# A change to a kernel

A Trainium2 kernel in raw Bass. Each change is traced through the code before it is run; then its result is given, and at the end why.

## The inputs

The reference program's inputs, by name, type and shape:

~~~text
x: float32 [100000, 64]
src: int32 [25000]
dst: int32 [25000]
edge_attr_64: float32 [25000, 64]
L0_gnn_W1: float32 [64, 64]
L0_gnn_b1: float32 [64]
L0_gnn_W2: float32 [64, 64]
L0_gnn_b2: float32 [64]
L1_gnn_W1: float32 [64, 64]
L1_gnn_b1: float32 [64]
L1_gnn_gamma1: float32 [64]
L1_gnn_beta1: float32 [64]
L1_gnn_W2: float32 [64, 64]
L1_gnn_b2: float32 [64]
L1_gnn_gamma2: float32 [64]
L1_gnn_beta2: float32 [64]
L1_gnn_W3: float32 [64, 64]
L1_gnn_b3: float32 [64]
L1_gnn_gamma3: float32 [64]
L1_gnn_beta3: float32 [64]
~~~

## The kernel

This version passes the check below. Parts that the changes do not touch are left out, as marked.

~~~python
import concourse.bass as bass
from concourse import mybir
from contextlib import ExitStack
F32 = mybir.dt.float32
F16 = mybir.dt.float16
I32 = mybir.dt.int32
ACT = mybir.ActivationFunctionType
ALU = mybir.AluOpType
AX = mybir.AxisListType
P = 128
N, E, F = 100000, 25000, 64
HYPER = 3125
EPS = 1e-5
G = 16
CHUNK = P * G
NC = -(-N // CHUNK)
# ... lines 17 to 23 stand in the diff
DUMMY = NP
TILES = -(-E // P)
LANES = 7
STEPS = TILES // LANES
# ... lines 28 to 33 stand in the diff
ROWS2 = TILES - P
# ... lines 35 to 38 left out
HW = F + 1
def node_chunks(table, rows=NP):
    return table[0:rows, :].rearrange("(c p g) f -> c p (g f)", p=P, g=G)
def window_of(i, b):
    return i * (SLOTS // DEPTH) + b // DEPTH
def chunk_of(view, c):
    return view[bass.ds(c, 1), :, :].rearrange("a p n -> (a p) n")
class Net:
    def __init__(self, nc, ctx, args):
        self.nc, self.args = nc, args
        def sb(name, shape, dt=F32):
            return ctx.enter_context(nc.sbuf_tensor(name, shape, dt))
        def dram(name, shape, dt=F32):
            return nc.dram_tensor(name, shape, dt, kind="Internal").ap()
        self.x_copied = ctx.enter_context(nc.semaphore("x_copied"))
        self.zeroed = ctx.enter_context(nc.semaphore("zeroed"))
        self.passed = ctx.enter_context(nc.semaphore("passed"))
# ... lines 56 to 61 stand in the diff
        self.hyper1 = dram("hyper1_rows", (HROWS, HW))
        self.hyper2 = dram("hyper2_rows", (HROWS, HW))
        self.src_padded = dram("src_padded", (TILES, P), I32)
        self.dst_padded = dram("dst_padded", (TILES, P), I32)
        self.same_dst = dram("same_dst", (TILES, P, P))
        self.summed = dram("summed_rows", (STEPS, P, LANES * F))
# ... lines 68 to 70 left out
        self.src_idx = sb("src_idx", [P, TILES], I32)
# ... lines 72 to 76 left out
        self.dinv = sb("dinv", [P, COLS])
        self.far_share = sb("far_share", [P, COLS])
        self.ident = sb("ident", [P, P])
        self.before = sb("before", [P, P])
# ... lines 81 to 86 stand in the diff
        self.gcn_b = sb("gcn_b", [P, 3])
# ... lines 88 to 91 left out
def wait_alone(engine, sem, value, net):
    engine.wait_ge(sem, value)
    engine.sem_inc(net.passed, 1)
class Chain:
    def __init__(self, engine, sem, base=0):
        self.engine, self.sem, self.base, self.n = engine, sem, base, 0
    def __call__(self, instruction):
        self.n += 1
        instruction.then_inc(self.sem, 1)
        self.engine.wait_ge(self.sem, self.base + self.n)
def load_tables(net):
    nc, a = net.nc, net.args
    with ExitStack() as ctx:
        def sb(name, shape, dt=F32):
            return ctx.enter_context(nc.sbuf_tensor(f"load_{name}", shape, dt))
# ... lines 107 to 109 left out
        rows = {n: sb(f"{n}_rows", [P, 2, P], I32) for n in names}
# ... lines 111 to 128 left out
        padded, edges_in, rows_ready, cols_ready = sem("padded"), sem("edges_in"), sem("rows_ready"), sem("cols_ready")
        consts_ready, zero_ready = sem("consts_ready"), sem("zero_ready")
        weights_in, padded_out = sem("weights_in"), sem("padded_out")
        flags_ready, flags_out, dve_step, pool_step = sem("flags_ready"), sem("flags_out"), sem("dve_step"), sem("pool_step")
        with nc.Block() as block:
# ... lines 134 to 173 left out
            def _(pool):
                for name in names:
                    nc.gpsimd.memset(rows[name][:, :, :], PAD_NODE).then_inc(padded, 1)
                for w in net.gcn_w:
# ... lines 178 to 183 stand in the diff
                                        base=0, pattern=[[-1, P]], channel_multiplier=1).then_inc(consts_ready, 1)
# ... lines 185 to 201 left out
            def _(dve):
                step = Chain(dve, dve_step)
# ... lines 204 to 210 stand in the diff
                step(nc.vector.tensor_reduce(last_tile[:, 1:2], worse[:, :], AX.X, ALU.max))
# ... lines 212 to 229 left out
                step(nc.vector.tensor_tensor(reaches[:, :, :], chunk_end[:, :].rearrange("o (c a) -> o c a", a=1).broadcast_to([1, NC, WINDOWS]),
                                             lowest_all[:, :].rearrange("o (a m) -> o a m", a=1).broadcast_to([1, NC, WINDOWS]), ALU.is_gt))
                step(nc.vector.tensor_tensor(reaches[:, :, :], reaches[:, :, :], window_no[:, :, :], ALU.mult))
                step(nc.vector.tensor_reduce(n_windows[:, :], reaches[:, :, :], AX.X, ALU.max))
# ... lines 234 to 240 stand in the diff
                    nc.tensor.transpose(cols[name][:, P:TILES], rows_f[name][0:ROWS2, 1, :],
                                        net.ident[0:ROWS2, 0:ROWS2]).then_inc(cols_ready, 1)
# ... lines 243 to 247 left out
def count_nodes(net):
    nc = net.nc
    half = COLS // 2
    with ExitStack() as ctx:
        def sb(name, shape, dt=F32):
            return ctx.enter_context(nc.sbuf_tensor(f"count_{name}", shape, dt))
        def sem(name):
            return ctx.enter_context(nc.semaphore(f"count_{name}"))
# ... lines 256 to 264 left out
        same = [sb(f"same{i}", [P, LANES, P]) for i in range(2)]
# ... lines 266 to 276 left out
        light_hot, light_used, counted = sem("light_hot"), sem("light_used"), sem("counted")
# ... lines 278 to 280 left out
        dve_step, earlier_ready, earlier_used, degree_ready, root_ready = sem("dve_step"), sem("earlier_ready"), sem("earlier_used"), sem("degree_ready"), sem("root_ready")
        scalars_ready, scalars_out = sem("scalars_ready"), sem("scalars_out")
        dst_rows = net.dst_padded.rearrange("(i u) k -> i u k", u=LANES)
        same_dst = net.same_dst.rearrange("(i u) p k -> i p u k", u=LANES)
# ... lines 285 to 446 left out
        def sb(name, shape, dt=F32):
            return ctx.enter_context(nc.sbuf_tensor(f"h{stage}_{name}", shape, dt))
        src_i, to_i = sb("src_i", [P, LANES], I32), sb("to_i", [P, LANES], I32)
        got, work, scal = sb("got", [P, LANES, F]), sb("work", [P, LANES, F]), sb("scal", [P, LANES, 2])
        mean, scale = sb("mean", [P, LANES]), sb("scale", [P, LANES])
        msg, summed = sb("msg", [P, LANES, HW]), sb("summed", [P, LANES, HW])
        same = sb("same", [P, LANES, P])
        sums = ctx.enter_context(nc.psum_tensor(f"h{stage}_sums", [P, 512], F32))
        idx_ready, gathered, same_in, act_in, act_out, msg_ready, sums_ready, summed_ready, added = (sems[n][0] for n in
            ("h_idx_ready", "h_gathered", "h_same_in", "h_act_in", "h_act_out", "h_msg_ready", "h_sums_ready", "h_summed_ready", "h_added"))
        dve_step, scal_in = sems["h_dve_step"][stage], sems["h_scal_in"][0]
# ... lines 458 to 469 left out
            def _(sp):
                tiles = net.same_dst.rearrange("(i u) p k -> i p u k", u=LANES)
                loop, first = light_rounds(sp)
                with loop as i:
                    r = i + first
                    sp.wait_ge(sums_ready, r)
                    sp.dma_start(same[:, :, :], tiles[bass.ds(i, 1), :, :, :].rearrange("a p u k -> (a p) u k")).then_inc(same_in, 16)
# ... lines 477 to 526 left out
            def _(act):
                loop, first = light_rounds(act)
                with loop as i:
                    r = i + first
                    if stage == 0:
                        act.wait_ge(act_in, 2 * r + 1)
                        nc.scalar.activation(scale[:, :], scale[:, :], ACT.Sqrt, bias=net.eps[:, :], scale=1.0 / F).then_inc(act_out, 1)
                    act.wait_ge(act_in, 2 * r + 2)
                    nc.scalar.activation(msg[:, :, 0:F], work[:, :, :], ACT.Relu).then_inc(act_out, 1 + (stage == 1))
            @block.tensor
            def _(pe):
                loop, first = light_rounds(pe)
                with loop as i:
                    r = i + first
                    pe.wait_ge(msg_ready, r + 1)
                    pe.wait_ge(act_out, 2 * r + 2)
                    pe.wait_ge(same_in, 16 * r + 16)
                    for u in range(LANES):
                        last = nc.tensor.matmul(sums[:, u * HW:(u + 1) * HW], same[:, u, :], msg[:, u, :], start=True, stop=True)
                    last.then_inc(sums_ready, 1)
def hyperedges_to_nodes(net, stage, sems):
# ... lines 548 to 551 left out
    with ExitStack() as ctx:
        def sb(name, shape, dt=F32):
            return ctx.enter_context(nc.sbuf_tensor(f"n{stage}_{name}", shape, dt))
        from_i, src_i, to_i = (sb(n, [P, LANES], I32) for n in ("from_i", "src_i", "to_i"))
        src_row = sb("src_row", [P, LANES, P], I32)
        got, last_got, scal = sb("got", [P, LANES, HW]), sb("last_got", [P, HW]), sb("scal", [P, LANES, 2])
        inverse, mean, mean_t, summed = sb("inverse", [P, LANES]), sb("mean", [P, LANES, F]), sb("mean_t", [F, LANES * P]), sb("summed", [P, LANES * F])
        same, earlier = sb("same", [P, LANES, P]), sb("earlier", [P, LANES, P])
        n_earlier, row, dummy = sb("n_earlier", [P, LANES]), sb("row", [P, LANES]), sb("dummy", [P, 1])
        turned = ctx.enter_context(nc.psum_tensor(f"n{stage}_turned", [P, 1024], F32))
        product = ctx.enter_context(nc.psum_tensor(f"n{stage}_product", [P, 512], F32))
        last_in, idx_ready, to_ready, gathered, row_in, row_used = (sems[n][0] for n in
            ("n_last_in", "n_idx_ready", "n_to_ready", "n_gathered", "n_row_in", "n_row_used"))
        mean_ready, turned_ready, mean_t_ready, product_ready, summed_ready, added, scal_in = (sems[n][0] for n in
            ("n_mean_ready", "n_turned_ready", "n_mean_t_ready", "n_product_ready", "n_summed_ready", "n_added", "n_scal_in"))
        dve_step = sems["n_dve_step"][stage]
# ... lines 568 to 574 left out
        def over(t, width):
            return t.rearrange("p (u o) -> p u o", o=1).broadcast_to([P, LANES, width])
        with nc.Block() as block:
            @block.sync
            def _(sp):
                sp.dma_start(last_got[:, :], table[HYPER - 1:HYPER, :].broadcast_to([P, HW])).then_inc(last_in, 16)
                loop, first = light_rounds(sp)
                with loop as i:
                    r = i + first
                    sp.wait_ge(row_used, r)
                    sp.dma_start(src_row[:, :, :].rearrange("p u k -> p (u k)"),
                                 net.src_padded.rearrange("(s u) k -> s (u k)", u=LANES)[bass.ds(i, 1), :]
                                 .broadcast_to([P, LANES * P])).then_inc(row_in, 16)
# ... lines 588 to 650 left out
            def _(pe):
                def through_w(n, tiles, to_sum):
                    pe.wait_ge(mean_ready, n)
                    for u in range(tiles):
                        last = nc.tensor.matmul(turned[0:F, u * P:(u + 1) * P], mean[:, u, :], to_sum(u), start=True, stop=True)
                    last.then_inc(turned_ready, 1)
                    pe.wait_ge(mean_t_ready, n)
                    for u in range(tiles):
                        last = nc.tensor.matmul(product[:, u * F:(u + 1) * F], mean_t[:, u * P:(u + 1) * P],
                                                net.conv_w[stage][:, :], start=True, stop=True)
                    last.then_inc(product_ready, 1)
                loop, first = light_rounds(pe)
                through_w(first + (stage + 1), 1, lambda u: net.ident[:, :])
# ... lines 664 to 678 stand in the diff
        ticks(i, turn - 1)
    if spills:
# ... lines 681 to 684 left out
def wait_chunks(engine, sem, before, chunks):
    if not isinstance(chunks, int) or chunks > 0:
        engine.wait_ge(sem, chunks + before)
def slot_rounds(k):
    return NC // SLOTS + (k < NC % SLOTS)
def norm_nodes(net):
    nc = net.nc
    with ExitStack() as ctx:
        def sb(name, shape, dt=F32):
            return ctx.enter_context(nc.sbuf_tensor(f"ln_{name}", shape, dt))
        def sem(name):
            return ctx.enter_context(nc.semaphore(f"ln_{name}"))
# ... lines 697 to 702 left out
        mean, var, scale = ([sb(f"{n}{k}", [P, G]) for k in range(SLOTS)] for n in ("mean", "var", "scale"))
# ... lines 704 to 707 left out
        mean_ready, dev_ready, sq_ready, var_ready, root_ready, scale_ready, scaled_ready, h_ready = (
            sem(n) for n in ("mean_ready", "dev_ready", "sq_ready", "var_ready", "root_ready", "scale_ready", "scaled_ready", "h_ready"))
        dve_step, scale_step = sem("dve_step"), sem("scale_step")
        loaded, x_stored, y_stored = ([sem(f"{n}{k}") for k in range(SLOTS)] for n in ("loaded", "x_stored", "y_stored"))
        x1, y = node_chunks(net.x1), node_chunks(net.y)
# ... lines 713 to 728 left out
                def store(c, k, i, kept):
                    sp.wait_ge(x_ready, c + 1)
                    sp.dma_start(chunk_of(x1, c), flat(xt[k])).then_inc(x_stored[k], 16)
# ... lines 732 to 813 left out
def gather_edges(net, layer, sems):
    nc = net.nc
    with ExitStack() as ctx:
        def sb(name, shape, dt=F32):
            return ctx.enter_context(nc.sbuf_tensor(f"e{layer}_{name}", shape, dt))
        src_i = [sb(f"src_i{b}", [P, LANES], I32) for b in range(SLOTS)]
        same = [sb(f"same{b}", [P, LANES, P]) for b in range(SLOTS)]
        got = [sb(f"got{b}", [P, LANES, F]) for b in range(SLOTS)]
        summed = [sb(f"summed{b}", [P, LANES * F]) for b in range(SLOTS)]
        sums = [ctx.enter_context(nc.psum_tensor(f"e{layer}_sums{b}", [P, 512], F32)) for b in range(SLOTS)]
        src_ready, sums_ready, summed_ready, v_copied = (sems[n][0] for n in
            ("src_ready", "sums_ready", "summed_ready", "v_copied"))
        same_in, gathered, summed_out = sems["same_in"], sems["gathered"], sems["summed_out"]
        steps, rounds = layer * STEPS, layer * ROUNDS
        src_cols = net.src_idx[:, :].rearrange("p (m u q) -> p m u q", u=LANES, q=DEPTH)
        same_dst = net.same_dst.rearrange("(m u q) p k -> m q p u k", u=LANES, q=DEPTH)
        with nc.Block() as block:
# ... lines 831 to 847 left out
                def gather(b):
                    for u in range(LANES):
                        pool.indirect_dma_start(out=got[b][:, u, :], out_offset=None, in_=net.y[:, :],
                                                in_offset=bass.IndirectOffsetOnAxis(ap=src_i[b][:, u:u + 1], axis=0)
                                                ).then_inc(gathered[b], 16)
# ... lines 853 to 862 left out
                def take_src(i, b):
                    nc.vector.tensor_copy(src_i[b][:, :], src_cols[:, bass.ds(window_of(i, b), 1), :, b % DEPTH].rearrange("p a u -> p (a u)")
                                          ).then_inc(src_ready, 1)
# ... lines 866 to 878 left out
            def _(act):
                with act.Fori(0, ROUNDS) as i:
                    for b in range(SLOTS):
                        act.wait_ge(summed_ready, i * SLOTS + (steps + b + 1))
                        act.dma_start(chunk_of(net.summed, i * SLOTS + b), summed[b][:, :]).then_inc(summed_out[b], 16)
                for b in range(SLOTS):
                    act.wait_ge(summed_out[b], 16 * (rounds + ROUNDS))
            @block.tensor
            def _(pe):
                def sum_rows(b, i):
                    pe.wait_ge(same_in[b], 16 * (rounds + i) + 16)
                    pe.wait_ge(gathered[b], 16 * LANES * (rounds + i) + 16 * LANES)
                    for u in range(LANES):
                        last = nc.tensor.matmul(sums[b][:, u * F:(u + 1) * F], same[b][:, u, :], got[b][:, u, :],
                                                start=True, stop=True)
                    last.then_inc(sums_ready, 1)
                for b in range(SLOTS):
                    sum_rows(b, 0)
                with pe.Fori(1, ROUNDS) as i:
# ... lines 898 to 905 stand in the diff
        to_add = [sb(f"to_add{b}", [P, LANES, F]) for b in range(SLOTS)]
        dst_i = [sb(f"dst_i{b}", [P, LANES], I32) for b in range(SLOTS)]
# ... lines 908 to 926 stand in the diff
                def stage(i, b):
                    sp.dma_start(to_add[b][:, :, :].rearrange("p u f -> p (u f)"), chunk_of(net.summed, i * SLOTS + b)).then_inc(add_in[b], 16)
# ... lines 929 to 960 left out
            def _(dve):
                def scale(c, k, i, kept):
# ... lines 963 to 966 left out
                def count(c, k, i, kept):
                    for h in range(2):
                        dve.wait_ge(z_ready, 2 * c + (halves + h + 1))
                        unit = z_half(c, k, h, kept)
# ... lines 971 to 994 stand in the diff
                    wait_chunks(act, t_ready, halves, 2 * (c - (SLOTS - 1)))
                    n = act.value_load(net.windows[0:1, bass.ds(c, 1)], min_val=0, max_val=WINDOWS)
                    for u in range(LANES):
                        act.wait_ge(added[u], n * (16 * DEPTH) + 16 * steps)
                    act.dma_start(rows[k][:, :, :].rearrange("p g f -> p (g f)"), chunk_of(v, c)).then_inc(loaded[k], 16)
                def copy(c, k, i, kept):
                    wait_chunks(act, m_ready, halves, 2 * (c - 1))
# ... lines 1002 to 1035 stand in the diff
                                               op0=ALU.mult, op1=ALU.add).then_inc(moments_ready, 1)
                dve.wait_ge(mixed_ready, layer + 1)
# ... lines 1038 to 1040 left out
                dve.wait_ge(root_ready, layer + 1)
                step(nc.vector.reciprocal(root[:, :], root[:, :]))
                step(nc.vector.tensor_tensor(factor[:, :], root[:, :], net.gamma[:, layer:layer + 1], ALU.mult))
# ... lines 1044 to 1060 stand in the diff
        z_in = [sb(f"z_in{k}", [P, G * F]) for k in range(2)]
        normed = [sb(f"normed{k}", [P, G * F]) for k in range(2)]
        rows = [sb(f"rows{k}", [P, G, F]) for k in range(SLOTS)]
# ... lines 1064 to 1089 stand in the diff
                chunk_ticks(act, (norm, 0))
# ... lines 1091 to 1097 stand in the diff
                    t.then_inc(t_ready, 1)
                chunk_ticks(pe, (turn, 0))
            @block.vector
            def _(dve):
# ... lines 1102 to 1124 stand in the diff
                        cut = TAIL_P // 16 * 16
                        pool.dma_start(tail[0:cut, :], flat[0:cut, :]).then_inc(stored[k], 16)
# ... lines 1127 to 1133 stand in the diff
        def sems(names, n):
            return {name: [ctx.enter_context(nc.semaphore(f"{name}{k}")) for k in range(n)] for name in names}
        with nc.sbuf_tensor("zero", [P, 2512], F32) as net.zero:
# ... lines 1137 to 1146 left out
        stats = ctx.enter_context(nc.sbuf_tensor("stats", [P, 2 * NC, 6], F32))
        factor = ctx.enter_context(nc.sbuf_tensor("factor", [P, 1], F32))
        offset = ctx.enter_context(nc.sbuf_tensor("offset", [P, 1], F32))
        edge_sems = sems(("src_ready", "sums_ready", "summed_ready", "v_copied"), 1) | sems(("same_in", "gathered", "summed_out"), SLOTS)
# ... lines 1151 to 1164 stand in the diff
    import numpy as np
# ... lines 1166 to 1176 left out
~~~

## The check

Each version is built for the chip and then run in the instruction-level simulator with its race detector on. The run must end, and the outputs must be finite and agree with the reference within bounds. A version can fail by a data race, a semaphore race, a deadlock, NaN or inf, wrong values, a read of memory that it has not written, or a refusal by the build. The simulator fills memory that was never written with NaN and refuses most reads of bytes that still belong to an earlier tile.

## Change 1, to the kernel above

~~~diff
--- before.py
+++ after.py
@@ -17,7 +17,9 @@
 NP = NC * CHUNK
 SLOTS = 4
 KEPT = 36
+KEPT_G = 28
 LOAD_LEAD = 2
+GW = F + 1
 SPILLED = (-(-(NC - KEPT) // 2), (NC - KEPT) // 2)
 TAIL_P = (N - (NC - 1) * CHUNK) // G
 COLS = NC * G
@@ -28,6 +30,7 @@
 ROUNDS = STEPS // SLOTS
 DEPTH = 2
 WINDOWS = STEPS // DEPTH
+TURN_CHUNKS = NC // ROUNDS
 REACH = DEPTH - 1
 EP = TILES * P
 PAD_NODE = NP - 1
@@ -56,6 +59,7 @@
         self.x1 = dram("x1_rows", (NP + P, F))
         self.conv = dram("conv_rows", (NP + P, F))
         self.y = dram("y_rows", (NP, F))
+        self.g = dram("g_rows", (NP, GW))
         self.v = dram("v_rows", (NP + LANES * P, F))
         self.z = dram("z_units", (NC, P, G // 2 * P))
         self.node_scalars = dram("node_scalars", (NP, 2))
@@ -81,6 +85,7 @@
         self.pair_mean = sb("pair_mean", [P, P])
         self.part = sb("part", [P, 1])
         self.eps = sb("eps", [P, 1])
+        self.ones = sb("ones", [F, P])
         self.conv_w = [sb(f"conv_w{i}", [F, F]) for i in range(2)]
         self.conv_b = [sb(f"conv_b{i}", [P, F]) for i in range(2)]
         self.gcn_w = [sb(f"gcn_w{i}", [P, P]) for i in range(3)]
@@ -178,6 +183,7 @@
                     nc.gpsimd.memset(w[:, :], 0.0).then_inc(zero_ready, 1)
                 nc.gpsimd.memset(zero[:, :], 0.0).then_inc(zero_ready, 1)
                 nc.gpsimd.memset(net.eps[:, :], EPS).then_inc(consts_ready, 1)
+                nc.gpsimd.memset(net.ones[:, :], 1.0).then_inc(consts_ready, 1)
                 step = Chain(pool, pool_step)
                 step(nc.gpsimd.memset(net.ident[:, :], 0.0))
                 nc.gpsimd.affine_select(out=net.ident[:, :], in_=net.ident[:, :], compare_op=ALU.not_equal, fill=1.0,
@@ -204,7 +210,7 @@
                 dve.wait_ge(edges_in, 144)
                 for name in names:
                     nc.vector.tensor_copy(rows_f[name][:, :, :], rows[name][:, :, :]).then_inc(rows_ready, 1)
-                dve.wait_ge(consts_ready, 7)
+                dve.wait_ge(consts_ready, 8)
                 dve.wait_ge(rows_ready, 3)
                 step(nc.vector.tensor_tensor(rows_f["next"][:, :, :], rows_f["dst"][:, :, :], rows_f["next"][:, :, :], ALU.is_gt))
                 step(nc.vector.tensor_reduce(worse[:, :], rows_f["next"][:, :, :], AX.X, ALU.max))
@@ -234,7 +240,7 @@
                 step(nc.vector.tensor_copy(net.windows[:, :], n_windows[:, :]))
             @block.tensor
             def _(pe):
-                pe.wait_ge(consts_ready, 7)
+                pe.wait_ge(consts_ready, 8)
                 pe.wait_ge(rows_ready, 3)
                 for name in ("src", "dst"):
                     nc.tensor.transpose(cols[name][:, 0:P], rows_f[name][:, 0, :], net.ident[:, :]).then_inc(cols_ready, 1)
@@ -664,15 +670,15 @@
                 with loop as i:
                     r = i + first
                     through_w(r + (stage + 2), LANES, lambda u: same[:, u, :])
-def chunk_ticks(engine, *stages, peeled=1, spills=True):
+def chunk_ticks(engine, *stages, peeled=1, spills=True, kept=KEPT):
     last_lag = max(lag for _, lag in stages)
-    turn = KEPT // SLOTS if spills else NC // SLOTS
+    turn = kept // SLOTS if spills else NC // SLOTS
     def ticks(i, at, k_range=range(SLOTS)):
         for k in k_range:
             for step, lag in stages:
                 n = SLOTS * at + k - lag
                 if 0 <= n < NC:
-                    step(SLOTS * i + (k - lag), n % SLOTS, i + (n // SLOTS - at), n < KEPT)
+                    step(SLOTS * i + (k - lag), n % SLOTS, i + (n // SLOTS - at), n < kept)
     for i in range(peeled):
         ticks(i, i)
     with engine.Fori(peeled, turn) as i:
@@ -898,8 +904,147 @@
                     for b in range(SLOTS):
                         pe.wait_ge(summed_ready, i * SLOTS + (steps + b + 1 - SLOTS))
                         sum_rows(b, i)
-def add_and_transform(net, layer, sems, stats, z_kept):
+def round_slots(q):
+    return len(range(q, TURN_CHUNKS, SLOTS))
+def normalise_and_gather(net, layer, sems, affine, g_kept):
     nc = net.nc
+    with ExitStack() as ctx:
+        def sb(name, shape, dt=F32):
+            return ctx.enter_context(nc.sbuf_tensor(f"g{layer}_{name}", shape, dt))
+        src_i = [sb(f"src_i{b}", [P, LANES], I32) for b in range(SLOTS)]
+        same = [sb(f"same{b}", [P, LANES, P]) for b in range(SLOTS)]
+        got = [sb(f"got{b}", [P, LANES, GW]) for b in range(SLOTS)]
+        summed = [sb(f"summed{b}", [P, LANES, F]) for b in range(SLOTS)]
+        edge_offset = sb("edge_offset", [P, LANES, F])
+        g_in = [sb(f"g_in{q}", [P, G, GW]) for q in range(SLOTS)]
+        v_out = [sb(f"v_out{q}", [P, G, F]) for q in range(SLOTS)]
+        node_offset = [sb(f"node_offset{q}", [P, G, F]) for q in range(2)]
+        sums = [ctx.enter_context(nc.psum_tensor(f"g{layer}_sums{b}", [P, 512], F32)) for b in range(SLOTS)]
+        src_ready, sums_ready, summed_ready, v_ready, norm_step = (sems[n][0] for n in
+            ("src_ready", "sums_ready", "summed_ready", "v_ready", "norm_step"))
+        same_in, gathered, summed_out, g_loaded, v_stored = (sems[n] for n in ("same_in", "gathered", "summed_out", "x_in", "stored"))
+        steps, rounds = layer * STEPS, layer * ROUNDS
+        past = layer - 1
+        src_cols = net.src_idx[:, :].rearrange("p (m u q) -> p m u q", u=LANES, q=DEPTH)
+        same_dst = net.same_dst.rearrange("(m u q) p k -> m q p u k", u=LANES, q=DEPTH)
+        v, g = node_chunks(net.v), node_chunks(net.g)
+        kept_rounds = KEPT_G // TURN_CHUNKS
+        steps_of_round = 2 * SLOTS + 2 * TURN_CHUNKS
+        factor_row, offset_row = affine[:, 0, :], affine[:, 1, :]
+        def over(t, n):
+            return t.rearrange("p (o f) -> p o f", o=1).broadcast_to([P, n, F])
+        def in_turn(edge_step, chunk):
+            for b in range(SLOTS):
+                edge_step(b)
+                for j in range(2 * b, min(2 * b + 2, TURN_CHUNKS)):
+                    chunk(j)
+        def by_rounds(engine, work):
+            work(0, True)
+            with engine.Fori(1, kept_rounds) as i:
+                work(i, True)
+            with engine.Fori(kept_rounds, ROUNDS - 1) as i:
+                work(i, False)
+            work(ROUNDS - 1, False)
+        with nc.Block() as block:
+            @block.sync
+            def _(sp):
+                def work(i, kept):
+                    def edge_step(b):
+                        if not isinstance(i, int) or i > 0:
+                            sp.wait_ge(sums_ready, i * SLOTS + (steps + b + 1 - SLOTS))
+                        sp.dma_start(same[b][:, :, :], same_dst[bass.ds(window_of(i, b), 1), b % DEPTH, :, :, :]
+                                     .rearrange("a p u k -> (a p) u k")).then_inc(same_in[b], 16)
+                    def chunk(j):
+                        if not kept:
+                            sp.wait_ge(v_ready, i * TURN_CHUNKS + (past * NC + j + 1 - SLOTS))
+                            sp.dma_start(g_in[j % SLOTS][:, :, :].rearrange("p g f -> p (g f)"), chunk_of(g, i * TURN_CHUNKS + j)
+                                         ).then_inc(g_loaded[j % SLOTS], 16)
+                    in_turn(edge_step, chunk)
+                by_rounds(sp, work)
+            @block.gpsimd
+            def _(pool):
+                def gather(b):
+                    for u in range(LANES):
+                        pool.indirect_dma_start(out=got[b][:, u, :], out_offset=None, in_=net.g[:, :],
+                                                in_offset=bass.IndirectOffsetOnAxis(ap=src_i[b][:, u:u + 1], axis=0)
+                                                ).then_inc(gathered[b], 16)
+                for b in range(SLOTS):
+                    pool.wait_ge(src_ready, steps + b + 1)
+                    gather(b)
+                with pool.Fori(1, ROUNDS) as i:
+                    for b in range(SLOTS):
+                        pool.wait_ge(sums_ready, i * SLOTS + (steps + b + 1 - SLOTS))
+                        wait_alone(pool, src_ready, i * SLOTS + (steps + b + 1), net)
+                        gather(b)
+            @block.vector
+            def _(dve):
+                def take_src(i, b):
+                    nc.vector.tensor_copy(src_i[b][:, :], src_cols[:, bass.ds(window_of(i, b), 1), :, b % DEPTH].rearrange("p a u -> p (a u)")
+                                          ).then_inc(src_ready, 1)
+                def work(i, kept):
+                    step = Chain(dve, norm_step, (i + past * ROUNDS) * steps_of_round)
+                    def edge_step(b):
+                        dve.wait_ge(summed_out[b], 16 * (rounds + i))
+                        dve.wait_ge(sums_ready, i * SLOTS + (steps + b + 1))
+                        got_sums = sums[b][:, 0:LANES * GW].rearrange("p (u f) -> p u f", f=GW)
+                        step(nc.vector.tensor_tensor(summed[b][:, :, :], got_sums[:, :, 0:F], over(factor_row, LANES), ALU.mult))
+                        step(nc.vector.tensor_tensor(edge_offset[:, :, :], over(offset_row, LANES),
+                                                     got_sums[:, :, F:GW].broadcast_to([P, LANES, F]), ALU.mult))
+                        nc.vector.tensor_tensor(summed[b][:, :, :], summed[b][:, :, :], edge_offset[:, :, :], ALU.add).then_inc(summed_ready, 1)
+                        if not (isinstance(i, int) and i == ROUNDS - 1):
+                            take_src(i + 1, b)
+                    def chunk(j):
+                        c, q = i * TURN_CHUNKS + j, j % SLOTS
+                        if kept:
+                            rows = g_kept[:, bass.ds(c, 1), :, 0:F].rearrange("p a g f -> p (a g) f")
+                        else:
+                            dve.wait_ge(g_loaded[q], 16 * ((i - kept_rounds) * round_slots(q) + (past * (ROUNDS - kept_rounds) * round_slots(q) + j // SLOTS + 1)))
+                            rows = g_in[q][:, :, 0:F]
+                        dve.wait_ge(v_stored[q], 16 * (i * round_slots(q) + (past * ROUNDS * round_slots(q) + j // SLOTS)))
+                        step(nc.vector.tensor_tensor(v_out[q][:, :, :], rows, over(factor_row, G), ALU.mult))
+                        step(nc.vector.tensor_tensor(node_offset[j % 2][:, :, :], over(offset_row, G),
+                                                     net.dinv[:, bass.ds(c * G, G)].rearrange("p (g o) -> p g o", o=1).broadcast_to([P, G, F]), ALU.mult))
+                        nc.vector.tensor_tensor(v_out[q][:, :, :], v_out[q][:, :, :], node_offset[j % 2][:, :, :], ALU.add).then_inc(v_ready, 1)
+                    in_turn(edge_step, chunk)
+                    assert step.n == steps_of_round
+                for b in range(SLOTS):
+                    take_src(0, b)
+                by_rounds(dve, work)
+            @block.scalar
+            def _(act):
+                def work(i, kept):
+                    def edge_step(b):
+                        act.wait_ge(summed_ready, i * SLOTS + (steps + b + 1))
+                        act.dma_start(chunk_of(net.summed, i * SLOTS + b), summed[b][:, :, :].rearrange("p u f -> p (u f)")
+                                      ).then_inc(summed_out[b], 16)
+                    def chunk(j):
+                        act.wait_ge(v_ready, i * TURN_CHUNKS + (past * NC + j + 1))
+                        act.dma_start(chunk_of(v, i * TURN_CHUNKS + j), v_out[j % SLOTS][:, :, :].rearrange("p g f -> p (g f)")
+                                      ).then_inc(v_stored[j % SLOTS], 16)
+                    in_turn(edge_step, chunk)
+                by_rounds(act, work)
+                for b in range(SLOTS):
+                    act.wait_ge(summed_out[b], 16 * (rounds + ROUNDS))
+                    act.wait_ge(v_stored[b], 16 * ROUNDS * round_slots(b) * layer)
+            @block.tensor
+            def _(pe):
+                def sum_rows(b, i):
+                    pe.wait_ge(same_in[b], 16 * (rounds + i) + 16)
+                    pe.wait_ge(gathered[b], 16 * LANES * (rounds + i) + 16 * LANES)
+                    for u in range(LANES):
+                        last = nc.tensor.matmul(sums[b][:, u * GW:(u + 1) * GW], same[b][:, u, :], got[b][:, u, :],
+                                                start=True, stop=True)
+                    last.then_inc(sums_ready, 1)
+                for b in range(SLOTS):
+                    sum_rows(b, 0)
+                with pe.Fori(1, ROUNDS) as i:
+                    for b in range(SLOTS):
+                        pe.wait_ge(summed_ready, i * SLOTS + (steps + b + 1 - SLOTS))
+                        sum_rows(b, i)
+def add_and_transform(net, layer, sems, stats, out_kept):
+    nc = net.nc
+    final = layer == 2
+    n_kept = KEPT if final else KEPT_G
     with ExitStack() as ctx:
         def sb(name, shape, dt=F32):
             return ctx.enter_context(nc.sbuf_tensor(f"t{layer}_{name}", shape, dt))
@@ -908,19 +1053,28 @@
         rows = [sb(f"rows{k}", [P, G, F]) for k in range(SLOTS)]
         turned = [sb(f"turned{k}", [P, G * F]) for k in range(2)]
         z_out = [sb(f"z_out{k}", [P, G * F]) for k in range(2)]
-        t_ps = [ctx.enter_context(nc.psum_tensor(f"t{layer}_t_ps{k}", [P, G * F], F32)) for k in range(2)]
-        m_ps = [ctx.enter_context(nc.psum_tensor(f"t{layer}_m_ps{k}", [P, G * F], F32)) for k in range(2)]
+        t_ps = [ctx.enter_context(nc.psum_tensor(f"t{layer}_t_ps{h}", [P, 512], F32)) for h in range(2)]
+        m_ps = [ctx.enter_context(nc.psum_tensor(f"t{layer}_m_ps{h}", [P, 512], F32)) for h in range(2)]
+        if not final:
+            b_ps = [ctx.enter_context(nc.psum_tensor(f"t{layer}_b_ps{k}", [P, G * F], F32)) for k in range(2)]
+            g_out = [sb(f"g_out{k}", [P, G, GW]) for k in range(2)]
         dst_ready, scaled_ready, t_ready, turned_ready, m_ready, z_ready, counted = (sems[n][0] for n in
             ("dst_ready", "scaled_ready", "t_ready", "turned_ready", "m_ready", "z_ready", "counted"))
-        add_in, added, loaded, z_stored = sems["add_in"], sems["added"], sems["loaded"], sems["z_stored"]
-        v = node_chunks(net.v)
+        back_ready, g_ready = sems["b_t_ready"][0], sems["rows_ready"][0]
+        add_in, added, loaded, out_stored = sems["add_in"], sems["added"], sems["loaded"], sems["z_stored"]
+        v, g = node_chunks(net.v), node_chunks(net.g)
+        stored_before = [layer * (NC - NC // 2), layer * (NC // 2)]
         dst_cols = net.dst_idx[:, :].rearrange("p (m u q) -> p m u q", u=LANES, q=DEPTH)
         steps, rounds = layer * STEPS, layer * ROUNDS
         chunks, halves = layer * NC, 2 * layer * NC
         def z_half(c, k, h, kept):
+            if kept and final:
+                return out_kept[:, bass.ds(c * (G * F) + h * 512, 512)]
+            return z_out[k % 2][:, h * 512:(h + 1) * 512]
+        def g_rows(c, k, kept):
             if kept:
-                return z_kept[:, bass.ds(c * (G * F) + h * 512, 512)]
-            return z_out[k % 2][:, h * 512:(h + 1) * 512]
+                return out_kept[:, bass.ds(c, 1), :, :].rearrange("p a g f -> p (a g) f")
+            return g_out[k % 2][:, :, :]
         with nc.Block() as block:
             @block.sync
             def _(sp):
@@ -971,24 +1125,39 @@
                         if isinstance(c, int) and c == NC - 1:
                             unit = unit.rearrange("q (j p) -> q j p", p=P)[:, :, 0:TAIL_P]
                         nc.vector.bn_stats(stats[:, bass.ds(2 * c + h, 1), :].rearrange("p a s -> p (a s)"), unit).then_inc(counted, 1)
-                chunk_ticks(dve, (scale, 0), (count, 3))
+                def back_rows(c, k, i, kept):
+                    dve.wait_ge(back_ready, c + (chunks + 1))
+                    if not kept:
+                        dve.wait_ge(out_stored[k % 2], 16 * (2 * i + (k // 2 + stored_before[k % 2])))
+                    dinv = net.dinv[:, bass.ds(c * G, G)].rearrange("p (g o) -> p g o", o=1)
+                    nc.vector.tensor_tensor(g_rows(c, k, kept)[:, :, 0:F], b_ps[k % 2][:, :].rearrange("p (g f) -> p g f", g=G),
+                                            dinv.broadcast_to([P, G, F]), ALU.mult)
+                    nc.vector.tensor_scalar(g_rows(c, k, kept)[:, :, F:GW], dinv, 1.0, None, ALU.mult).then_inc(g_ready, 1)
+                chunk_ticks(dve, (scale, 0), (count, 3), *([] if final else [(back_rows, 3)]), kept=n_kept)
             @block.tensor
             def _(pe):
                 def turn(c, k, i, kept):
                     pe.wait_ge(scaled_ready, c + (chunks + 1))
-                    wait_chunks(pe, turned_ready, halves, 2 * (c - 1))
                     for j in range(G // 2):
-                        t = nc.tensor.transpose(t_ps[k % 2][:, j * P:(j + 1) * P],
+                        if j % 4 == 0:
+                            wait_chunks(pe, turned_ready, halves, 2 * c + (j // 4 - 1))
+                        t = nc.tensor.transpose(t_ps[j // 4][:, j % 4 * P:(j % 4 + 1) * P],
                                                 rows[k][:, 2 * j:2 * j + 2, :].rearrange("p g f -> p (g f)"), net.ident[:, :])
                         if j % 4 == 3:
                             t.then_inc(t_ready, 1)
                 def product(c, k, i, kept):
-                    wait_chunks(pe, z_ready, halves, 2 * (c - 1))
                     for h in range(2):
+                        wait_chunks(pe, z_ready, halves, 2 * c + (h - 1))
                         pe.wait_ge(turned_ready, 2 * c + (halves + h + 1))
-                        nc.tensor.matmul(m_ps[k % 2][:, h * 512:(h + 1) * 512], net.gcn_w[layer][:, :],
+                        nc.tensor.matmul(m_ps[h][:, :], net.gcn_w[layer][:, :],
                                          turned[k % 2][:, h * 512:(h + 1) * 512], start=True, stop=True).then_inc(m_ready, 1)
-                chunk_ticks(pe, (turn, 0), (product, 1))
+                def back(c, k, i, kept):
+                    pe.wait_ge(z_ready, 2 * c + (halves + 2))
+                    wait_chunks(pe, g_ready, chunks, c - 1)
+                    for j in range(G // 2):
+                        t = nc.tensor.transpose(b_ps[k % 2][:, j * P:(j + 1) * P], z_out[k % 2][:, j * P:(j + 1) * P], net.ident[:, :])
+                    t.then_inc(back_ready, 1)
+                chunk_ticks(pe, (turn, 0), (product, 1), *([] if final else [(back, 2)]), kept=n_kept)
             @block.scalar
             def _(act):
                 def load(c, k, i, kept):
@@ -1002,34 +1171,43 @@
                     for h in range(2):
                         part = slice(h * 512, (h + 1) * 512)
                         act.wait_ge(t_ready, 2 * c + (halves + h + 1))
-                        nc.scalar.activation(turned[k % 2][:, part], t_ps[k % 2][:, part], ACT.Copy).then_inc(turned_ready, 1)
+                        nc.scalar.activation(turned[k % 2][:, part], t_ps[h][:, :], ACT.Copy).then_inc(turned_ready, 1)
                 def relu(c, k, i, kept):
-                    if not kept:
+                    if not final:
                         wait_chunks(act, counted, halves, 2 * (c - 1))
-                        act.wait_ge(z_stored[k % 2], 16 * (2 * i + k // 2 - KEPT // 2 + layer * SPILLED[k % 2]))
+                        wait_chunks(act, back_ready, chunks, c - 1)
+                    elif not kept:
+                        wait_chunks(act, counted, halves, 2 * (c - 1))
+                        act.wait_ge(out_stored[k % 2], 16 * (2 * i + (k // 2 - KEPT // 2 + stored_before[k % 2])))
                     for h in range(2):
                         act.wait_ge(m_ready, 2 * c + (halves + h + 1))
-                        nc.scalar.activation(z_half(c, k, h, kept), m_ps[k % 2][:, h * 512:(h + 1) * 512], ACT.Relu,
+                        nc.scalar.activation(z_half(c, k, h, kept), m_ps[h][:, :], ACT.Relu,
                                              bias=net.gcn_b[:, layer:layer + 1]).then_inc(z_ready, 1)
-                    if not kept:
+                    if final and not kept:
                         act.wait_ge(z_ready, 2 * c + (halves + 2))
-                        act.dma_start(chunk_of(net.z, c), z_out[k % 2][:, :]).then_inc(z_stored[k % 2], 16)
-                chunk_ticks(act, (load, 0), (copy, LOAD_LEAD), (relu, LOAD_LEAD + 1))
+                        act.dma_start(chunk_of(net.z, c), z_out[k % 2][:, :]).then_inc(out_stored[k % 2], 16)
+                def store(c, k, i, kept):
+                    act.wait_ge(g_ready, c + (chunks + 1))
+                    act.dma_start(chunk_of(g, c), g_rows(c, k, kept).rearrange("p g f -> p (g f)")).then_inc(out_stored[k % 2], 16)
+                chunk_ticks(act, (load, 0), (copy, LOAD_LEAD), (relu, LOAD_LEAD + 1), *([] if final else [(store, LOAD_LEAD + 2)]), kept=n_kept)
                 for k in range(2):
-                    act.wait_ge(z_stored[k], 16 * SPILLED[k] * (layer + 1))
-def batch_norm_factors(net, layer, sems, stats, factor, offset):
+                    act.wait_ge(out_stored[k], 16 * (stored_before[k] + (SPILLED[k] if final else NC // 2 + (k < NC % 2))))
+def batch_norm_factors(net, layer, sems, stats, factor, offset, affine):
     nc = net.nc
     with ExitStack() as ctx:
         def sb(name, shape, dt=F32):
             return ctx.enter_context(nc.sbuf_tensor(f"f{layer}_{name}", shape, dt))
         mv, moments, mean, var, square, root = sb("mv", [P, 2]), sb("moments", [P, 2]), sb("mean", [P, 1]), sb("var", [P, 1]), sb("square", [P, 1]), sb("root", [P, 1])
         mixed = ctx.enter_context(nc.psum_tensor(f"f{layer}_mixed", [P, 512], F32))
-        moments_ready, mixed_ready, var_ready, root_ready, dve_step = (sems[n][0] for n in
-            ("moments_ready", "mixed_ready", "var_ready", "root_ready", "factor_step"))
+        moments_ready, mixed_ready, var_ready, root_ready, dve_step, diagonal_ready, affine_ready = (sems[n][0] for n in
+            ("moments_ready", "mixed_ready", "var_ready", "root_ready", "factor_step", "diagonal_ready", "affine_ready"))
+        final = layer == 2
+        diagonal = sb("diagonal", [F, 2 * F])
+        affine_ps = ctx.enter_context(nc.psum_tensor(f"f{layer}_affine_ps", [P, 512], F32))
         with nc.Block() as block:
             @block.vector
             def _(dve):
-                step = Chain(dve, dve_step, layer * 8)
+                step = Chain(dve, dve_step, layer * 9)
                 step(nc.vector.bn_aggr(mv[:, :], stats[:, :, :].rearrange("p c s -> p (c s)")))
                 step(nc.vector.tensor_copy(moments[:, 0:1], mv[:, 0:1]))
                 nc.vector.scalar_tensor_tensor(out=moments[:, 1:2], in0=mv[:, 0:1], scalar=mv[:, 0:1], in1=mv[:, 1:2],
@@ -1044,17 +1222,25 @@
                 step(nc.vector.tensor_tensor(offset[:, :], mean[:, :], factor[:, :], ALU.mult))
                 step(nc.vector.tensor_tensor(offset[:, :], net.beta[:, layer:layer + 1], offset[:, :], ALU.subtract))
                 assert step.n == 8
+                if not final:
+                    for n, column in enumerate((factor, offset)):
+                        nc.vector.tensor_scalar(diagonal[:, n * F:(n + 1) * F], net.ident[0:F, 0:F], column[0:F, :], None, ALU.mult
+                                                ).then_inc(diagonal_ready, 1)
+                    dve.wait_ge(affine_ready, layer + 1)
+                    step(nc.vector.tensor_copy(affine[:, :, :].rearrange("p n f -> p (n f)"), affine_ps[:, 0:2 * F]))
             @block.tensor
             def _(pe):
                 pe.wait_ge(moments_ready, layer + 1)
                 nc.tensor.matmul(mixed[:, 0:2], net.pair_mean[:, :], moments[:, :], start=True, stop=True).then_inc(mixed_ready, 1)
+                if not final:
+                    pe.wait_ge(diagonal_ready, 2 * (layer + 1))
+                    nc.tensor.matmul(affine_ps[:, 0:2 * F], net.ones[:, :], diagonal[:, :], start=True, stop=True).then_inc(affine_ready, 1)
             @block.scalar
             def _(act):
                 act.wait_ge(var_ready, layer + 1)
                 nc.scalar.activation(root[:, :], var[:, :], ACT.Sqrt, bias=net.eps[:, :]).then_inc(root_ready, 1)
 def normalise(net, layer, sems, factor, offset, out, z_kept):
     nc = net.nc
-    final = layer == 2
     with ExitStack() as ctx:
         def sb(name, shape, dt=F32):
             return ctx.enter_context(nc.sbuf_tensor(f"b{layer}_{name}", shape, dt))
@@ -1064,26 +1250,27 @@
         ps = [ctx.enter_context(nc.psum_tensor(f"b{layer}_ps{k}", [P, G * F], F32)) for k in range(SLOTS)]
         normed_ready, t_ready, rows_ready = (sems[n][0] for n in ("normed_ready", "b_t_ready", "rows_ready"))
         z_loaded, stored, x_in = sems["z_loaded"], sems["stored"], sems["x_in"]
-        y, x1 = node_chunks(net.y), node_chunks(net.x1)
+        x1 = node_chunks(net.x1)
         out_chunks = node_chunks(out, (NC - 1) * CHUNK)
         chunks = layer * NC
+        stored_before = [layer * ROUNDS * round_slots(k) for k in range(SLOTS)]
+        loaded_before = [layer * (NC - KEPT_G) // TURN_CHUNKS * round_slots(k) for k in range(SLOTS)]
         with nc.Block() as block:
             @block.sync
             def _(sp):
                 def load(c, k, i, kept):
                     if not kept:
-                        wait_chunks(sp, normed_ready, chunks, c - 1)
+                        wait_chunks(sp, normed_ready, 0, c - 1)
                         sp.dma_start(z_in[k % 2][:, :], chunk_of(net.z, c)).then_inc(z_loaded[k % 2], 16)
-                    if final:
-                        sp.wait_ge(stored[k], 16 * (i + layer * slot_rounds(k)))
-                        sp.dma_start(rows[k][:, :, :].rearrange("p g f -> p (g f)"), chunk_of(x1, c)).then_inc(x_in[k], 16)
+                    sp.wait_ge(stored[k], 16 * (i + stored_before[k]))
+                    sp.dma_start(rows[k][:, :, :].rearrange("p g f -> p (g f)"), chunk_of(x1, c)).then_inc(x_in[k], 16)
                 chunk_ticks(sp, (load, 0))
             @block.scalar
             def _(act):
                 def norm(c, k, i, kept):
                     wait_chunks(act, t_ready, chunks, c - 1)
                     if not kept:
-                        act.wait_ge(z_loaded[k % 2], 16 * (2 * i + k // 2 - KEPT // 2 + layer * SPILLED[k % 2]) + 16)
+                        act.wait_ge(z_loaded[k % 2], 16 * (2 * i + k // 2 - KEPT // 2) + 16)
                     z = z_kept[:, bass.ds(c * (G * F), G * F)] if kept else z_in[k % 2][:, :]
                     nc.scalar.activation(normed[k % 2][:, :], z, ACT.Identity, bias=offset[:, :], scale=factor[:, :]
                                          ).then_inc(normed_ready, 1)
@@ -1091,7 +1278,7 @@
             @block.tensor
             def _(pe):
                 def turn(c, k, i, kept):
-                    pe.wait_ge(normed_ready, c + (chunks + 1))
+                    pe.wait_ge(normed_ready, c + 1)
                     wait_chunks(pe, rows_ready, chunks, c - (SLOTS - 1))
                     for j in range(G // 2):
                         t = nc.tensor.transpose(ps[k][:, j * P:(j + 1) * P], normed[k % 2][:, j * P:(j + 1) * P], net.ident[:, :])
@@ -1102,23 +1289,15 @@
                 def finish(c, k, i, kept):
                     dve.wait_ge(t_ready, c + (chunks + 1))
                     got = ps[k][:, :].rearrange("p (g f) -> p g f", g=G)
-                    if final:
-                        dve.wait_ge(x_in[k], 16 * i + 16)
-                        nc.vector.tensor_tensor(rows[k][:, :, :], got, rows[k][:, :, :], ALU.add).then_inc(rows_ready, 1)
-                    else:
-                        dve.wait_ge(stored[k], 16 * (i + layer * slot_rounds(k)))
-                        nc.vector.tensor_tensor(rows[k][:, :, :], got,
-                                                net.dinv[:, bass.ds(c * G, G)].rearrange("p (g o) -> p g o", o=1).broadcast_to([P, G, F]),
-                                                ALU.mult).then_inc(rows_ready, 1)
+                    dve.wait_ge(x_in[k], 16 * (i + loaded_before[k]) + 16)
+                    nc.vector.tensor_tensor(rows[k][:, :, :], got, rows[k][:, :, :], ALU.add).then_inc(rows_ready, 1)
                 chunk_ticks(dve, (finish, 0))
             @block.gpsimd
             def _(pool):
                 def store(c, k, i, kept):
                     pool.wait_ge(rows_ready, c + (chunks + 1))
                     flat = rows[k][:, :, :].rearrange("p g f -> p (g f)")
-                    if not final:
-                        pool.dma_start(chunk_of(y, c), flat).then_inc(stored[k], 16)
-                    elif not (isinstance(c, int) and c == NC - 1):
+                    if not (isinstance(c, int) and c == NC - 1):
                         pool.dma_start(chunk_of(out_chunks, c), flat).then_inc(stored[k], 16)
                     else:
                         tail = out[(NC - 1) * CHUNK:N, :].rearrange("(p g) f -> p (g f)", g=G)
@@ -1127,7 +1306,7 @@
                         pool.dma_start(tail[cut:TAIL_P, :], flat[cut:TAIL_P, :]).then_inc(stored[k], 16)
                 chunk_ticks(pool, (store, 0))
                 for k in range(SLOTS):
-                    pool.wait_ge(stored[k], 16 * (slot_rounds(k) * (layer + 1) + (final and k == 0)))
+                    pool.wait_ge(stored[k], 16 * (stored_before[k] + slot_rounds(k) + (k == 0)))
 def build_network(nc, args, out, upto=99):
     with ExitStack() as ctx:
         net = Net(nc, ctx, args)
@@ -1151,14 +1330,20 @@
         node_sems = sems(("add_in",), SLOTS) | sems(("added",), LANES)
         node_sems |= sems(("dst_ready", "scaled_ready", "t_ready", "turned_ready", "m_ready", "z_ready", "counted"), 1)
         node_sems |= sems(("z_stored",), 2) | sems(("loaded",), SLOTS)
-        norm_sems = sems(("normed_ready", "b_t_ready", "rows_ready"), 1) | sems(("z_loaded",), 2) | sems(("stored", "x_in"), SLOTS)
-        factor_sems = sems(("moments_ready", "mixed_ready", "var_ready", "root_ready", "factor_step"), 1)
-        for layer in range(3):
-            gather_edges(net, layer, edge_sems)
-            with nc.sbuf_tensor(f"z_kept{layer}", [P, KEPT * G * F], F32) as z_kept:
-                add_and_transform(net, layer, node_sems, stats, z_kept)
-                batch_norm_factors(net, layer, factor_sems, stats, factor, offset)
-                normalise(net, layer, norm_sems, factor, offset, out, z_kept)
+        norm_sems = sems(("normed_ready", "b_t_ready", "rows_ready", "v_ready", "norm_step"), 1) | sems(("z_loaded",), 2)
+        norm_sems |= sems(("stored", "x_in"), SLOTS)
+        factor_sems = sems(("moments_ready", "mixed_ready", "var_ready", "root_ready", "factor_step", "diagonal_ready", "affine_ready"), 1)
+        affine = ctx.enter_context(nc.sbuf_tensor("affine", [P, 2, F], F32))
+        gather_edges(net, 0, edge_sems)
+        for layer in range(2):
+            with nc.sbuf_tensor(f"g_kept{layer}", [P, KEPT_G, G, GW], F32) as g_kept:
+                add_and_transform(net, layer, node_sems | norm_sems, stats, g_kept)
+                batch_norm_factors(net, layer, factor_sems, stats, factor, offset, affine)
+                normalise_and_gather(net, layer + 1, edge_sems | norm_sems, affine, g_kept)
+        with nc.sbuf_tensor("z_kept", [P, KEPT * G * F], F32) as z_kept:
+            add_and_transform(net, 2, node_sems | norm_sems, stats, z_kept)
+            batch_norm_factors(net, 2, factor_sems, stats, factor, offset, affine)
+            normalise(net, 2, norm_sems, factor, offset, out, z_kept)
 _INS = ["x", "src", "dst", "L0_gnn_W1", "L0_gnn_b1", "L0_gnn_W2", "L0_gnn_b2"] + [
     f"L1_gnn_{n}{i}" for i in (1, 2, 3) for n in ("W", "b", "gamma", "beta")]
 def kernel(**inputs):
~~~

### Trace

1. The hunks, in order.
- Constants: `KEPT_G = 28`, `GW = 65`, `TURN_CHUNKS = NC // ROUNDS`. From the code: NC = 49, TILES = 196, STEPS = 28, ROUNDS = 7, so TURN_CHUNKS = 7.
- New DRAM table `g` (NP, 65) and new SBUF `ones` [64, 128].
- One more memset on `consts_ready`; both waits go from 7 to 8.
- `chunk_ticks` takes `kept`.
- New `normalise_and_gather`: four PSUM banks `sums`, SBUF `got`, `g_in`, `v_out`, `node_offset`, `edge_offset`; semaphores `v_ready`, `norm_step`, `x_in`, `stored`.
- `add_and_transform`: `t_ps` and `m_ps` become one bank per half, with new waits; new `b_ps` (2 × 2 banks) and `g_out`; new stages `back`, `back_rows`, `store`; `b_t_ready`, `rows_ready`, `z_stored` reused.
- `batch_norm_factors`: `diagonal`, `affine_ps`, `affine`; chain base `layer * 9`.
- `normalise`: final layer only, with new bases.
- `build_network`: new call order, `g_kept` [128, 28, 16, 65].

2. Constants and PSUM space. The added memset gives one more increment and both printed waits rise to 8. PSUM in layers 0 and 1 holds 2 + 2 + 4 = 8 banks, all that exist. `sums` takes 7 × 65 = 455 ≤ 512 columns.

3. SBUF space. `g_kept` is 28 × 4160 = 116,480 bytes per partition, against 147,456 for `z_kept`. `add_and_transform` adds only 8,320 for `g_out`, so it shrinks. `normalise_and_gather` holds 112 + 14,336 + 7,280 + 7,168 + 1,792 + 16,640 + 16,384 + 8,192 = 71,904, and 188,384 with `g_kept`. The persistent buffers are partly left out, so the total is not formed.

4. `t_ps[h]`. Is bank h rewritten while ScalarE still reads it? The turn of chunk c, half h, waits `turned_ready >= halves + 2c + h - 1`. The copy of chunk c−1, half h, is increment 2(c−1) + h + 1 = 2c + h − 1. For c = 1 the waits are 1 and 2; for c = 48 they are 95 and 96. `m_ps[h]` against `z_ready` has the same arithmetic. Each value names exactly the reader that must finish.

5. Do the tighter waits form a cycle? PE tick T issues turn(T), product(T−1), back(T−2). ACT tick T issues load(T), copy(T−2), relu(T−3), store(T−4). DVE tick T issues scale(T), count(T−3), back_rows(T−3).
- turn(c) needs copy(c−1), in ACT tick c+1.
- load(c+1) ahead of it waits `t_ready` for 2(c−2), the turns through c−3.
- relu(c−3) in ACT tick c needs product(c−3) (PE tick c−2), count(c−5) and back(c−5).
- store(c−4) needs back_rows(c−4), DVE tick c−1, which needs back(c−4), PE tick c−2.
- back(c−2) in PE tick c needs relu(c−2), ACT tick c+1, which needs product(c−2), PE tick c−1.
Every PE wait points to work that rests on earlier PE ticks. The waits of `scale` are left out.

6. `z_out` and `b_ps` reuse. relu(c) waits `counted >= 2(c-1)` and `back_ready >= c-1`, which cover both readers of chunk c−2. back(c) waits `g_ready >= chunks + c - 1`, the increment of back_rows(c−2).

7. What does `g_ready` stand for? `back_rows` issues two VectorE instructions. The first, `tensor_tensor(g_rows(c, k, kept)[:, :, 0:F], b_ps[k % 2]..., ALU.mult)`, carries no increment. The second, `tensor_scalar(...[:, :, F:GW], dinv, 1.0, ...)`, carries `.then_inc(g_ready, 1)`. The store DMA reads all 65 columns after that increment, and back(c+2) rewrites `b_ps`. Does the increment cover the first instruction? The Trainium skill, "PSUM — Partial Sum Buffer", states that the VectorE queue is strict FIFO and that an attached update fires on completion. The Trainium skill, "VectorE: DVE Perf Modes", warns that a next instruction can read the writer's last elements stale, so the drain is no visibility fence. That warning concerns a read by the following instruction; the two instructions here write disjoint columns and the reader waits for the later one to complete. In-order completion across two VectorE instructions is not stated outright, so a doubt remains, but no certain fault.

8. `out_stored`. Every chunk is stored in layers 0 and 1: 25 on parity 0, 24 on parity 1, matching `stored_before`. back_rows(28): k = 0, i = 7, wait 16 × 14, the stores of chunks 0, 2, …, 26. This covers the last store out of that slot for later chunks: c = 30 waits 16 × 15, the store of 28.

9. Can different completions meet that wait? Kept chunks do not wait on `out_stored`, so stores of chunks c and c+2 on one semaphore can be in flight together. For c = 28 the value 224 is the total of all stores issued on parity 0, since store(28) needs back_rows(28) first. From then on, store(c) follows back_rows(c), which followed the wait for the full earlier total. The waited values are therefore always whole totals. The final waits are 16 × 25 and 16 × 24. In layer 2, relu(36) waits 16 × (18 − 18 + 50), the carried total.

10. `normalise_and_gather`, edge side. The waits on `sums_ready`, `summed_ready`, `summed_out`, `gathered` carry bases `steps` and `rounds`, continuing from layer 0's 28 and 7. `edge_offset` is rewritten in step b+1 after the unchained add of step b read it. Between them stands `step(...summed[b+1]...)`, whose wait passes after a later VectorE instruction has completed, the same in-order reliance as step 7. `take_src(i + 1, b)` follows `sums_ready`, which follows `gathered[b]`. `steps_of_round` = 8 + 14 = 22 equals the chained count, since j runs 0 to 6.

11. Node side. `round_slots` is 2, 2, 2, 1. `v_stored[q]` at i = 0, j = 4 waits 16, the store of j = 0. At i = 1, j = 0 it waits 32; at j = 3 it waits 16. kept_rounds = 4 covers chunks 0 to 27. The load of chunk 28 waits `v_ready >= 25`. Slot reuse: (i, j = 4) waits through chunk c−4, the same slot. (i+1, j = 0) reuses the slot of chunk c−3, (i, j = 4), but waits `c + 1 - SLOTS` = c − 3 increments, which is only chunks through c−4.

12. Real numbers for that gap. Chunk 35 (i = 5, j = 0) loads into `g_in[0]` after `v_ready >= 35 + 1 - 4 = 32`, the increment of chunk 31. Chunk 32 (i = 4, j = 4) reads `g_in[0]` and gives increment 33. Does another SP wait close it? Just before, edge_step(0) of round 5 waits `sums_ready >= steps + 17`, the matmuls of round 4, b = 0, which need only `summed_ready` of round 3. Chunk 36 against 33 on `g_in[1]` waits 33 and needs 34. Chunk 37 (j = 2, slot 2) against 34 (j = 6) waits 34 and needs 35. Nothing orders the DMA write of chunk 35 after VectorE's read of chunk 32. It is not ordered after the load of chunk 32 either, so two DMAs share `x_in0`, and DVE's wait `g_loaded[0] >= 32` for chunk 32 can be met by mixed increments.

13. Remaining places. The factor chain has 9 steps in layers 0 and 1, base 18 in layer 2. `loaded_before` = 2 × 21 // 7 × slots = 12 or 6 matches 3 rounds × 2 layers. `stored_before` = 14 × slots matches. `diagonal` and `ones` both start at partition 0.

14. Weighing. The missing order on `g_in` at round boundaries holds on every schedule, first at chunk 35 in layer 1. The unordered write against the read of chunk 32 should be reported as a data race. The ambiguous `x_in0` wait is a second candidate from the same line, and the in-order reliance of step 7 would also show as a data race. The forecast is a data race.

Verdict before the run: it fails with a data race (chance of passing: 6 in 100).

### Result

The version failed with a data race.

~~~text
RaceCondition: Single-core race (core 0)
WRITE(g1_g_in0) without proper synchronization with prior op WRITE(g1_g_in0) that updates x_in0 to 32, but this WRITE only waited on x_in0 >= 16. Both are SDMA packets (numbered per (queue, engine) ring, over the whole run, in the order their producers registered them): prior is packets on HWDGE queue of SP (qSPDynamicHW) engines 0,1,2,3,4,5,6,7,8,9,10,11,12,13,14,15 (#282 on engine 0); current is packets on HWDGE queue of SP (qSPDynamicHW) engines 0,1,2,3,4,5,6,7,8,9,10,11,12,13,14,15 (#287 on engine 0): same ring (engine 0), but no packet from #282 up to (not including) #287 carries DMB or W [cut]
Prior Instruction I-5957 :  SP DMACopy out=[dt.float32@g1_g_in0_set:[[1040, 128], [1, 1040]], R64[SP_bcreg0_lo:SP_bcreg0_hi]] in=[dt.float32@g_rows_set:R[SP_tmp_5955][[1040, 128], [1, 1040]], R64[SP_bcreg0_lo:SP_bcreg0_hi]] queue=qSPDynamicHW mode=Copy oob_is_err=True cce_op=AluOpType.bypass single_packet=False ant_dge_precooked=True  update:S[x_in0]+=16
Current Instruction I-5903 :  SP DMACopy out=[dt.float32@g1_g_in0_set:[[1040, 128], [1, 1040]], R64[SP_bcreg0_lo:SP_bcreg0_hi]] in=[dt.float32@g_rows_set:R[SP_tmp_5901][[1040, 128], [1, 1040]], R64[SP_bcreg0_lo:SP_bcreg0_hi]] queue=qSPDynamicHW mode=Copy oob_is_err=True cce_op=AluOpType.bypass single_packet=False ant_dge_precooked=True  update:S[x_in0]+=16
~~~

## Trying a fix

Steps 11, 12 and 14 found it: the prior and current SP writes of `g1_g_in0` fit chunks 32 and 35, bringing `x_in0` to 32 and 48. Only `x_in0 >= 16` was known. The load must wait through chunk c−3, the nearest slot reuse. The message is cut.

~~~diff
--- before.py
+++ after.py
@@ -957,5 +957,5 @@
                     def chunk(j):
                         if not kept:
-                            sp.wait_ge(v_ready, i * TURN_CHUNKS + (past * NC + j + 1 - SLOTS))
+                            sp.wait_ge(v_ready, i * TURN_CHUNKS + (past * NC + j + 2 - SLOTS))
                             sp.dma_start(g_in[j % SLOTS][:, :, :].rearrange("p g f -> p (g f)"), chunk_of(g, i * TURN_CHUNKS + j)
                                          ).then_inc(g_loaded[j % SLOTS], 16)
~~~

Chunk 35 now waits for 33, chunk 36 for 34 and chunk 37 for 35; each follows VectorE's read and its `g_loaded` wait. Slots reused after four or seven chunks are covered too. SP and VectorE share one order of steps, and the load needs only chunk c−3, so no cycle arises. The counts do not change. The remaining risk is a hidden fault in layer 2 or `normalise`, whose printed bases agree, so a pass is likely. Chance of passing: 80 in 100.

The patched version stopped with an error in the simulator.

~~~text
RuntimeError: Attempt to update semaphore #235 stored0 in software dma but it must start at 0 and instead its value is 448
~~~

### A second try, on top of the first

The race is gone, and the fault it hid now shows: `v_stored` is `sems["stored"]`, raised by ACT's stores. Slot 0 has two stores a round, seven rounds, two layers: 28 × 16 = 448, the value the message gives for `stored0`. `normalise` then raises it from `pool.dma_start`, a software DMA, whose semaphore must be 0 at first use; the Trainium skill, "DMA: Bandwidth & Descriptors", has that rule. The reuse in the line unpacking `v_stored` set it off. A repair needs completion semaphores for Pool without ACT's counts. `gathered` has four, raised only by Pool's gathers, all awaited: 3 × 7 × 7 = 147 DMAs a slot. New semaphores would also serve but spend more. No other printed semaphore is raised first by ACT or SP, then Pool.

~~~diff
--- before.py
+++ after.py
@@ -1250,9 +1250,9 @@
         ps = [ctx.enter_context(nc.psum_tensor(f"b{layer}_ps{k}", [P, G * F], F32)) for k in range(SLOTS)]
         normed_ready, t_ready, rows_ready = (sems[n][0] for n in ("normed_ready", "b_t_ready", "rows_ready"))
-        z_loaded, stored, x_in = sems["z_loaded"], sems["stored"], sems["x_in"]
+        z_loaded, stored, x_in = sems["z_loaded"], sems["gathered"], sems["x_in"]
         x1 = node_chunks(net.x1)
         out_chunks = node_chunks(out, (NC - 1) * CHUNK)
         chunks = layer * NC
-        stored_before = [layer * ROUNDS * round_slots(k) for k in range(SLOTS)]
+        stored_before = [(layer + 1) * ROUNDS * LANES for k in range(SLOTS)]
         loaded_before = [layer * (NC - KEPT_G) // TURN_CHUNKS * round_slots(k) for k in range(SLOTS)]
         with nc.Block() as block:
@@ -1344,5 +1344,5 @@
             add_and_transform(net, 2, node_sems | norm_sems, stats, z_kept)
             batch_norm_factors(net, 2, factor_sems, stats, factor, offset, affine)
-            normalise(net, 2, norm_sems, factor, offset, out, z_kept)
+            normalise(net, 2, edge_sems | norm_sems, factor, offset, out, z_kept)
 _INS = ["x", "src", "dst", "L0_gnn_W1", "L0_gnn_b1", "L0_gnn_W2", "L0_gnn_b2"] + [
     f"L1_gnn_{n}{i}" for i in (1, 2, 3) for n in ("W", "b", "gamma", "beta")]
~~~

`stored` now serves only ACT's stores, and Pool's final stores continue `gathered` from 147 × 16 = 2352, a count built wholly by software DMAs. SP's first wait and Pool's last one take the same base, and the tensor engine waited for that total in layer 2. No semaphore is added. The risks are that the simulator treats gathers and plain Pool copies differently, or that the last stage holds another fault; both look small. Chance of passing: 82 in 100.

The patched version passed the check.

The first patch ended the race, and the last run bears out the start-at-zero cause; the patched version was not run on a chip. Both faults are cured. The first patch asks more order than needed for j = 3 to 6, where the slot's last user is seven or four chunks back. The count of `gathered` in layer 0 rests partly on left-out lines 853 to 862, and agrees with the tensor engine's printed waits. The change is kept whole, and the printed code shows no further place to mend.

## Why change 1 failed

Two rules decide the case. Sharing a queue does not order the writes of two DMAs; the completion semaphore does. An increment that a wait did not count is safe when it is ordered after that wait, or after the increments that the wait counted. A refill that waits for VectorE's last use of the slot has this order, since VectorE waited for the earlier load first. Before the change there was no `g_in`.

The second rule, named in the second try, is that a software DMA's semaphore be 0 at its first use by such a DMA. The simulator enforces this at the semaphore's first use by software DMA, even where ACT's DMAs raised it before. Before the change `stored` was raised by `pool.dma_start` alone in every layer, so its count began at 0 there and carried over. The change gave its first two layers to ACT's stores.

A chip is exposed to the race too (not run): chunk 35's rows can land before chunk 32's are read, giving wrong `v` rows.

The trace in hindsight. Steps 11 and 12 decided the first fault; 32 against 33, 33 against 34 and 34 against 35 recount correctly.

Step 12's "need only `summed_ready` of round 3" is false: `sum_rows` also waits on `same_in[0]` and `gathered[0]`. Both rest on round 3 work, so the finding stands.

Step 14 expected the write against VectorE's read; the message names the two loads of step 12. The `x_in0` ambiguity comes from the same wait and goes with the repair.

Step 13 matched the value of `stored_before` but did not ask which kind of DMA had raised `stored`, so the second fault went unseen.

The patched version keeps the lines doubted in steps 7 and 10 and passes, so the check accepts that in-order reliance. Steps 2, 3 and 5 rested partly on left-out lines.

To carry over. When a slot index restarts each round and the round length is not a multiple of the slot count, list each slot's users across a round boundary and check that the refill waits at least through the slot's true previous user, which may be nearer than `SLOTS` chunks back. When a semaphore is reused, check which kind of DMA raised it before, as well as its count.
